# A change to a kernel

A Trainium2 kernel in raw Bass. Each change is traced through the code before it is run; then its result is given, and at the end why.

## The inputs

From the reference program:

~~~python
kernel_name = 'mk_gnn_ffn_d1_gnn_r8_20da40'
~~~

The reference program's inputs, by name, type and shape:

~~~text
x: float32 [1250, 512]
src: int32 [20000]
dst: int32 [20000]
edge_weight1: float32 [20000, 1]
L0_gnn_eps: float32 [4]
L0_gnn_We: float32 [4, 1, 512]
L0_gnn_be: float32 [4, 512]
L0_gnn_W1: float32 [4, 512, 512]
L0_gnn_b1: float32 [4, 512]
L0_gnn_gamma: float32 [4, 512]
L0_gnn_beta: float32 [4, 512]
L0_gnn_W2: float32 [4, 512, 512]
L0_gnn_b2: float32 [4, 512]
L0_ffn_gate_w: float32 [64, 512]
L0_ffn_w1: float32 [64, 512, 256]
L0_ffn_w3: float32 [64, 512, 256]
L0_ffn_w2: float32 [64, 256, 512]
L0_ffn_sw1: float32 [512, 512]
L0_ffn_sw3: float32 [512, 512]
L0_ffn_sw2: float32 [512, 512]
~~~

## The kernel

This version passes the check below. Parts that the changes do not touch are left out, as marked.

~~~python
import concourse.bass as bass
from concourse import mybir
from contextlib import ExitStack
F32, BF16 = mybir.dt.float32, mybir.dt.bfloat16
I32, U32 = mybir.dt.int32, mybir.dt.uint32
ALU = mybir.AluOpType
ACT = mybir.ActivationFunctionType
AX = mybir.AxisListType
P = 128
N, D, E, L = 1250, 512, 20000, 4
NT = -(-N // P)
NP = NT * P
LAST = N - (NT - 1) * P
KC = D // P
EP = 125
EC = E // EP
BN_EPS = LN_EPS = 1e-5
HB = NT // 2
HALF_MAX = (E - 1) // P + 1 + HB - 1
MAIN = [-(-E * HB * P // N // P) + HB // 2 + 1 + 3, -(-E * (N - HB * P) // N // P) + HB // 2 + 3]
MT = sum(MAIN)
RING = 8
assert MT % RING == 0
OVER = [HALF_MAX - m for m in MAIN]
OV0 = [MT + RING, MT + RING + OVER[0]]
COLS = MT + RING + sum(OVER)
B_AT = 1024
ROWS = 160
RROWS = ROWS * NT + 16
NX, KX, HX = 64, 2, 256
CAP = 1024
SCALE = 2.5
XOVER = (N * KX - 1) // P
XT = NX + XOVER
XC = HX // P
WR = 4
REC = 4
class Chain:
    def __init__(self, engine, sem):
        self.engine, self.sem, self.base, self.n = engine, sem, 0, 0
    def __call__(self, instruction):
        self.mark(instruction)
        self.wait()
    def mark(self, instruction):
        instruction.then_inc(self.sem, 1)
        self.n += 1
    def count(self):
        return self.base + self.n
    def wait(self):
        self.engine.wait_ge(self.sem, self.count())
    def enter(self, i, per):
        self.before, self.per = self.base + self.n, per
        self.base, self.n = self.before + i * per, 0
    def leave(self, rounds):
        assert self.n == self.per, (self.n, self.per)
        self.base, self.n = self.before + rounds * self.per, 0
def at_least(engine, sem, value):
    if not isinstance(value, int) or value > 0:
        engine.wait_ge(sem, value)
def build(nc, x, src, dst, ew, eps, We, be, W1, b1, gamma, beta, W2, b2,
          gate_w, xw1, xw3, xw2, sw1, sw3, sw2, out, scratch):
    xb_dram, rec_dram, xn_dram, tok_dram, y_dram = scratch
    with ExitStack() as ctx:
        def sb(name, shape, dt=F32):
            return ctx.enter_context(nc.sbuf_tensor(name, shape, dt))
        def sem(name):
            return ctx.enter_context(nc.semaphore(name))
        def inside(buffer, layout):
            at, views = 0, []
            for parts, dims, dt in layout:
                n = 1
                for d in dims:
                    n *= d
                v = buffer[0:parts, at:at + n]
                at += n
                if dt is not F32:
                    v = v.bitcast(dt)
                if len(dims) > 1:
                    names = "abcd"[:len(dims)]
                    v = v.rearrange(f"p ({' '.join(names)}) -> p {' '.join(names)}", **dict(zip(names, dims)))
                views.append(v)
            return views
        turned = sb("turned", [P, KC * NP])
        hidden_ = sb("hidden_", [P, KC * NP])
        flight = sb("flight", [P, RING * D])
        rows = sb("rows", [P, 3 * D])
# ... lines 87 to 92 left out
        [xres] = inside(turned, [(P, (NT, D), F32)])
        [w3s] = inside(mixed, [(P, (KC, D), F32)])
        [cmpx] = inside(rows, [(P, (XOVER, NX), F32)])
        srcE, dstE, ewE, buckI, buckE, slotF, slotT, slotI, recE, memb, cumu = inside(
            turned, [(EP, (EC,), t) for t in (I32, I32, F32, I32, F32, F32, F32, U32)]
            + [(EP, (EC, REC), F32), (EP, (NT, EC), F32), (EP, (NT, EC), F32)])
        vrow, brow, rrow, tmpc, padrec, vrow0 = inside(
            hidden_, [(P, (COLS,), F32)] * 4 + [(P, (P, REC), F32), (1, (COLS,), F32)])
        lg, both, run, pos, slotm, oh0 = inside(
            flight, [(P, (NT, NX), F32), (P, (NT, NX), F32), (P, (NT + 1, NX), F32)] + [(P, (NT, NX), F32)] * 3)
        oh = [oh0, sb("oh1", [P, NT, NX])]
        xeT, sg, hh, hT, ysb = inside(
            hidden_, [(P, (2, KC, P), F32), (P, (2, HX), F32), (P, (2, HX), F32), (P, (2, XC, P), F32), (P, (WR, D), F32)])
        ident = sb("ident", [P, P])
        below = sb("below", [P, P])
        ones = sb("ones", [P, P])
        zeros_h = sb("zeros_h", [P, D], BF16)
        lane = sb("lane", [P, P])
        vrows = sb("vrows", [3 * L * KC, P])
        vecs = sb("vecs", [P, 3, L, KC])
        zrow = sb("zrow", [P, EC])
        rowtot = sb("rowtot", [EP, NT])
        prior = sb("prior", [EP, NT])
        cnt = sb("cnt", [P, NT])
        cntI = sb("cntI", [P, NT], I32)
        tiles = sb("tiles", [P, NT])
        TS = sb("TS", [P, NT])
        Dd = sb("Dd", [P, NT + 1])
        DD = sb("DD", [P, NT])
        bankI = sb("bankI", [P, COLS], I32)
        NCH = -(-COLS // P)
        rowsel = sb("rowsel", [P, NCH], U32)
        idxT = sb("idxT", [P, COLS], U32)
        wT = sb("wT", [P, COLS])
        dloc = sb("dloc", [P, COLS])
        rec4 = sb("rec4", [EP, 4, REC])
# ... lines 129 to 152 left out
        flagI = sb("flagI", [1, 2], I32)
# ... lines 154 to 171 left out
        tokid = sb("tokid", [P, NT], I32)
# ... lines 173 to 185 left out
        ps = ctx.enter_context(nc.psum_tensor("ps", [P, 8, D], F32))
        s_idle = sem("idle")
        s_const = sem("constants")
        s_zro = sem("zero_bf16")
        s_ldx = sem("x_loaded")
        s_lde = sem("edges_loaded")
        s_padm = sem("pad_records_made")
        s_padw = sem("pad_records_stored")
        s_slot = sem("slots_known")
        s_rot = sem("row_totals_known")
        s_cntp = sem("counts_summed")
        s_rowp = sem("row_numbers_known")
        s_rowt = sem("row_numbers_turned")
        s_rsel = sem("row_numbers_ready")
        s_c4 = sem("pool_copies")
        s_scat = sem("records_scattered")
        s_rowg = sem("record_rows_gathered")
        s_plane = sem("record_planes_turned")
        s_tab = sem("tile_tables_ready")
# ... lines 205 to 212 left out
        s_ldv = sem("vectors_loaded")
# ... lines 214 to 253 left out
        s_scx = sem("tokens_scattered")
# ... lines 255 to 287 left out
        s_fin = sem("final_sum")
        def hold(engine, s, value):
            engine.wait_ge(s, value)
            engine.sem_inc(s_idle, 1)
        def halves(l):
            return [(h, sum(MAIN[:h]), MAIN[h] // RING, MAIN[h] % RING) for h in range(2)]
        block = ctx.enter_context(nc.Block())
        @block.sync
        def _(sp):
            xr = x[0:(NT - 1) * P, :].rearrange("(t p) d -> p t d", p=P)
            sp.dma_start(dstE[:, :], dst.rearrange("(p c) -> p c", p=EP)).then_inc(s_lde, 16)
            sp.dma_start(srcE[:, :], src.rearrange("(p c) -> p c", p=EP)).then_inc(s_lde, 16)
            sp.dma_start(ewE[:, :], ew.rearrange("(p c) o -> p (c o)", p=EP)).then_inc(s_lde, 16)
            for v, a in enumerate((b1, gamma, beta)):
                sp.dma_start(vrows[v * L * KC:(v + 1) * L * KC, :], a.rearrange("l (c p) -> (l c) p", p=P)).then_inc(s_ldv, 16)
            sp.wait_ge(s_const, 1)
            sp.dma_start(hin[:, 0:NT - 1, :], xr).then_inc(s_ldx, 16)
            sp.dma_start(hin[0:LAST, NT - 1, :], x[(NT - 1) * P:N, :]).then_inc(s_ldx, 16)
            sp.dma_start(epsb[:, :], eps.partition_broadcast(P)).then_inc(s_ldx, 16)
            sp.wait_ge(s_padm, 1)
            full = RROWS // P
            sp.dma_start(rec_dram[0:full * P, :].rearrange("(r p) c -> p r c", p=P),
                         padrec[:, :, :].rearrange("p a b -> p (a b)").unsqueeze(1).broadcast_to([P, full, P * REC])
                         ).then_inc(s_padw, 16)
            sp.dma_start(rec_dram[full * P:RROWS, :],
                         padrec[0:RROWS - full * P, :, :].rearrange("p a b -> p (a b)")).then_inc(s_padw, 16)
            sp.dma_start(gw[:, :], gate_w).then_inc(s_gw, 16)
            sp.wait_ge(s_ztab, 1)
            sp.dma_start(tok_dram.rearrange("(p j) o -> p (j o)", p=P), ztab[:, :]).then_inc(s_ztw, 16)
            def load_expert(e, k, done):
                sp.dma_start(w13[:, k, :, 0, :], xw1[bass.ds(e, 1), :, :].rearrange("o (p k) n -> (o p) k n", k=KC)).then_inc(done, 16)
                sp.dma_start(w13[:, k, :, 1, :], xw3[bass.ds(e, 1), :, :].rearrange("o (p k) n -> (o p) k n", k=KC)).then_inc(done, 16)
                sp.dma_start(w2e[:, k, :, :], xw2[bass.ds(e, 1), :, :].rearrange("o (p k) n -> (o p) k n", k=XC)).then_inc(done, 16)
            sp.wait_ge(s_zro, 1)
            sp.dma_start(y_dram[NX * P:XT * P, :].rearrange("(p t) (a c) -> p (t a) c", p=P, a=2),
                         zeros_h[:, :].bitcast(F32).unsqueeze(1).broadcast_to([P, XOVER * 2, D // 2])).then_inc(s_yz, 16)
            for e in range(WR):
                load_expert(e, e, s_w[e])
# ... lines 326 to 352 left out
            def store_y(j, k):
                at_least(sp, s_yc, j + 1)
                sp.dma_start(y_dram[bass.ds(j * P, P), :], ysb[:, k, :]).then_inc(s_ys[k], 16)
            def expert_traffic(j, k):
                sp.wait_ge(s_g2, j - WR + 1)
                load_expert(j, k, s_w[k])
                if not isinstance(j, int) or j > WR:
                    store_y(j - WR - 1, (k - 1) % WR)
# ... lines 361 to 371 left out
                def traffic(o):
                    at_least(sp, s_va, o * 3)
                    e = sp.value_load(eovI[0:1, bass.ds(o, 1)], min_val=0, max_val=NX - 1)
                    load_expert(e, 0, s_vw)
                    sp.wait_ge(s_va, o * 3 + 3)
                    sp.dma_start(y_dram[bass.ds((o + NX) * P, P), :], ysb[:, 0, :]).then_inc(s_vs, 16)
# ... lines 378 to 384 left out
            sp.wait_ge(s_out, 16 * NT)
        @block.gpsimd
        def _(pool):
            nc.gpsimd.memset(hin[:, NT - 1, :], 0.0).then_inc(s_const, 1)
            nc.gpsimd.memset(padrec[:, :, :], 0.0).then_inc(s_c4, 1)
            pool.wait_ge(s_c4, 1)
            nc.gpsimd.memset(padrec[:, :, 1], 65536.0).then_inc(s_padm, 1)
            nc.gpsimd.memset(ones[:, :], 1.0).then_inc(s_c4, 1)
            nc.gpsimd.memset(ident[:, :], 0.0).then_inc(s_c4, 1)
            pool.wait_ge(s_c4, 3)
            nc.gpsimd.affine_select(out=below[:, :], in_=ones[:, :], compare_op=ALU.is_gt, fill=0.0, base=0,
                                    pattern=[[1, P]], channel_multiplier=-1).then_inc(s_const, 1)
            nc.gpsimd.affine_select(out=ident[:, :], in_=ident[:, :], compare_op=ALU.not_equal, fill=1.0, base=0,
                                    pattern=[[-1, P]], channel_multiplier=1).then_inc(s_const, 1)
            nc.gpsimd.iota(lane[:, :], [[1, P]], base=0, channel_multiplier=0,
                           allow_small_or_imprecise_dtypes=True).then_inc(s_const, 1)
            for a, n, v in ((0, MAIN[0], 0), (MAIN[0], MAIN[1], B_AT), (MT, RING, 0),
                            (OV0[0], OVER[0], MAIN[0]), (OV0[1], OVER[1], B_AT + MAIN[1])):
                nc.gpsimd.iota(vrow[:, a:a + n], [[1, n]], base=v, channel_multiplier=0,
                               allow_small_or_imprecise_dtypes=True).then_inc(s_const, 1)
            nc.gpsimd.affine_select(out=valid[:, :], in_=ones[:, 0:1], compare_op=ALU.is_gt, fill=0.0, base=LAST,
                                    pattern=[[0, 1]], channel_multiplier=-1).then_inc(s_const, 1)
            nc.gpsimd.iota(tokid[:, :], [[P, NT]], base=0, channel_multiplier=1).then_inc(s_const, 1)
            pool.wait_ge(s_slot, 1)
            pool.wait_ge(s_padw, 32)
            recs = rec_dram.rearrange("r (e c) -> (r e) c", c=REC)
            def scatter(i):
                nc.gpsimd.tensor_copy(rec4[:, :, :], recE[:, bass.ds(i * 4, 4), :]).then_inc(s_c4, 1)
                nc.gpsimd.tensor_copy(idx4[:, :], slotI[:, bass.ds(i * 4, 4)]).then_inc(s_c4, 1)
                hold(pool, s_c4, i * 2 + 5)
                for k in range(4):
                    pool.indirect_dma_start(recs, bass.IndirectOffsetOnAxis(ap=idx4[:, k:k + 1], axis=0),
                                            rec4[:, k, :], None).then_inc(s_scat, 16)
            scatter(0)
            with pool.Fori(1, EC // 4) as i:
                hold(pool, s_scat, 64 * i)
                scatter(i)
            pool.wait_ge(s_rsel, NCH)
            pool.wait_ge(s_scat, 64 * (EC // 4))
            for c in range(NCH):
                n = min(P, COLS - c * P)
                pool.indirect_dma_start(ring[0:n, c, :], None, rec_dram,
                                        bass.IndirectOffsetOnAxis(ap=rowsel[0:n, c:c + 1], axis=0)).then_inc(s_rowg, 16)
            pool.wait_ge(s_tab, 1)
            needed = [pool.value_load(flagI[0:1, h:h + 1], min_val=0, max_val=HALF_MAX) for h in range(2)]
            with pool.Fori(0, L) as l:
                hold(pool, s_st, (l + 1) * NT * 16)
                def gather(t, k):
                    hold(pool, s_free, l * MT + t + 1)
                    pool.indirect_dma_start(ring[:, k, :], None, xb_dram,
                                            bass.IndirectOffsetOnAxis(ap=cur[:, k:k + 1], axis=0)).then_inc(s_g[k], 16)
                for h, first, groups, rest in halves(l):
# ... lines 437 to 441 left out
                    with pool.If(needed[h] > MAIN[h]):
                        with pool.Fori(0, OVER[h]) as o:
                            hold(pool, s_ou[h], l * OVER[h] + o + 1)
                            nc.gpsimd.tensor_copy(ovi[:, :], idxT[:, bass.ds(o + OV0[h], 1)]).then_inc(s_oi[h], 1)
                            hold(pool, s_oi[h], l * OVER[h] + o + 1)
                            pool.indirect_dma_start(ovx[:, :], None, xb_dram,
                                                    bass.IndirectOffsetOnAxis(ap=ovi[:, :], axis=0)).then_inc(s_og[h], 16)
            pool.wait_ge(s_ztw, 16)
            pool.wait_ge(s_tabx, 1)
            for k in range(KX):
                for t in range(NT):
                    n = min(P, N - t * P)
                    pool.indirect_dma_start(tok_dram, bass.IndirectOffsetOnAxis(ap=tabx[0:n, k, t:t + 1], axis=0),
                                            tokid[0:n, t:t + 1], None).then_inc(s_scx, 16)
            pool.wait_ge(s_tok, 16)
            pool.wait_ge(s_xnw, 16 * NT)
            def tokens(g):
                if not isinstance(g, int):
                    hold(pool, s_tx, g * WR)
                nc.gpsimd.tensor_copy(icur[:, :], tokT[:, bass.ds(g * WR, WR)]).then_inc(s_ic, 1)
                hold(pool, s_ic, g + 1)
                for k in range(WR):
                    pool.indirect_dma_start(xe[:, k, :], None, xn_dram,
                                            bass.IndirectOffsetOnAxis(ap=icur[:, k:k + 1], axis=0)).then_inc(s_xg[k], 16)
# ... lines 466 to 472 left out
                def over_tokens(o):
                    if not isinstance(o, int):
                        hold(pool, s_vp, o * 4)
                    nc.gpsimd.tensor_copy(icur[:, 0:1], tokT[:, bass.ds(o + NX, 1)]).then_inc(s_vi, 1)
                    hold(pool, s_vi, o + 1)
                    pool.indirect_dma_start(xe[:, 0, :], None, xn_dram,
                                            bass.IndirectOffsetOnAxis(ap=icur[:, 0:1], axis=0)).then_inc(s_vg, 16)
# ... lines 480 to 492 left out
        @block.scalar
        def _(act):
            chain = Chain(act, s_act)
            act.wait_ge(s_ln, 1)
            nc.scalar.activation(t1[:, :], t0[:, :], ACT.Sqrt).then_inc(s_lnq, 1)
            act.wait_ge(s_tab, 3)
            nc.scalar.copy(cur[:, :], idxT[:, 0:RING]).then_inc(s_first, 1)
            act.wait_ge(s_first, 1)
            act.sem_inc(s_free, RING)
            needed = [act.value_load(flagI[0:1, h:h + 1], min_val=0, max_val=HALF_MAX) for h in range(2)]
            with act.Fori(0, L) as l:
                def message(t, k):
                    act.wait_ge(s_y, (l * MT + t + 1) * 2)
                    nc.scalar.activation(ring[:, k, :], ring[:, k, :], ACT.Relu).then_inc(s_m, 1)
                    nc.scalar.copy(cur[:, k:k + 1], idxT[:, bass.ds(t + RING, 1)]).then_inc(s_m, 1)
                use = 0
                for h, first, groups, rest in halves(l):
# ... lines 510 to 555 left out
            def turned(j, k):
                act.wait_ge(s_tx, j + 1)
                at_least(act, s_g1, j - 1)
                nc.scalar.copy(xeT[:, k % 2, :, :].rearrange("p k n -> p (k n)"), ps[:, k % 2, :]).then_inc(s_xt, 1)
            def sigmoid(j, k):
                act.wait_ge(s_g1, j + 1)
                at_least(act, s_hh, j - 1)
                nc.scalar.activation(sg[:, k % 2, :], ps[:, 2 + k % 2, 0:HX], ACT.Sigmoid).then_inc(s_sig, 1)
            def result(j, k, turn):
                act.wait_ge(s_g2, j + 1)
                at_least(act, s_ys[k], turn * 16)
                nc.scalar.copy(ysb[:, k, :], ps[:, 6 + k % 2, :]).then_inc(s_yc, 1)
            def step(g, k):
                j = g * WR + k
                static = isinstance(j, int)
                if not static or j < NX:
                    sigmoid(j, k)
                if not static or j + 1 < NX:
                    turned(j + 1, (k + 1) % WR)
                if not static or j >= 2:
                    result(j - 2, (k - 2) % WR, g + (k - 2) // WR)
# ... lines 577 to 588 left out
                def over_act(o):
                    act.wait_ge(s_vp, o * 4 + 1)
                    nc.scalar.copy(xeT[:, 0, :, :].rearrange("p k n -> p (k n)"), ps[:, 0, :]).then_inc(s_va, 1)
                    act.wait_ge(s_vp, o * 4 + 2)
                    nc.scalar.activation(sg[:, 0, :], ps[:, 2, 0:HX], ACT.Sigmoid).then_inc(s_va, 1)
                    act.wait_ge(s_vp, o * 4 + 4)
                    at_least(act, s_vs, o * 16)
                    nc.scalar.copy(ysb[:, 0, :], ps[:, 6, :]).then_inc(s_va, 1)
# ... lines 597 to 600 left out
        def _(dve):
            chain = Chain(dve, s_dve)
            V = nc.vector
            def rsqrt_step():
                chain(V.reciprocal(t1[:, :], t1[:, :]))
                chain(V.tensor_tensor(t2[:, :], t1[:, :], t1[:, :], ALU.mult))
                chain(V.tensor_tensor(t2[:, :], t2[:, :], t0[:, :], ALU.mult))
                chain(V.tensor_scalar(t2[:, :], t2[:, :], -0.5, 1.5, ALU.mult, ALU.add))
                chain(V.tensor_tensor(t1[:, :], t1[:, :], t2[:, :], ALU.mult))
            V.memset(zeros_h[:, :], 0.0).then_inc(s_zro, 1)
            V.memset(ztab[:, :], 0).then_inc(s_ztab, 1)
            chain(V.memset(zrow[:, :], 0.0))
            dve.wait_ge(s_lde, 48)
            chain.mark(V.memset(recE[:, :, 3], 0.0))
            chain.mark(V.tensor_copy(recE[:, :, 0], srcE[:, :]))
            chain.mark(V.tensor_copy(recE[:, :, 1], dstE[:, :]))
            chain.mark(V.tensor_copy(recE[:, :, 2], ewE[:, :]))
            chain(V.tensor_scalar(buckI[:, :], dstE[:, :], 7, None, ALU.arith_shift_right))
            chain(V.tensor_copy(buckE[:, :], buckI[:, :]))
            for b in range(NT):
                chain(V.tensor_scalar(memb[:, b, :], buckE[:, :], float(b), None, ALU.is_equal))
                chain(V.tensor_tensor_scan(cumu[:, b, :], memb[:, b, :], zrow[0:EP, :], 0.0, ALU.add, ALU.add))
            V.tensor_copy(rowtot[:, :], cumu[:, :, EC - 1]).then_inc(s_rot, 1)
            dve.wait_ge(s_cntp, 2)
            chain(V.tensor_copy(prior[:, :], ps[0:EP, 0, 0:NT]))
            chain(V.tensor_copy(cnt[:, :], ps[:, 1, 0:NT]))
            for b in range(NT):
                chain(V.tensor_scalar(slotT[:, :], cumu[:, b, :], prior[:, b:b + 1], float(b * ROWS * P - 1), ALU.add, ALU.add))
                chain(V.tensor_tensor(slotT[:, :], slotT[:, :], memb[:, b, :], ALU.mult))
                if b == 0:
                    chain(V.tensor_copy(slotF[:, :], slotT[:, :]))
                else:
                    chain(V.tensor_tensor(slotF[:, :], slotF[:, :], slotT[:, :], ALU.add))
            V.tensor_copy(slotI[:, :], slotF[:, :]).then_inc(s_slot, 1)
            chain(V.tensor_scalar(tiles[:, :], cnt[:, :], float(P - 1), None, ALU.add))
            chain(V.tensor_copy(cntI[:, :], tiles[:, :]))
            chain(V.tensor_scalar(cntI[:, :], cntI[:, :], 7, None, ALU.arith_shift_right))
            chain(V.tensor_copy(tiles[:, :], cntI[:, :]))
            for h in range(2):
                s = slice(h * HB, (h + 1) * HB)
                chain(V.tensor_tensor_scan(TS[:, s], tiles[:, s], zrow[:, 0:HB], float(h * B_AT), ALU.add, ALU.add))
            chain(V.tensor_scalar(flagI[0:1, 0:1], TS[0:1, HB - 1:HB], 0.0, None, ALU.add))
            chain(V.tensor_scalar(flagI[0:1, 1:2], TS[0:1, NT - 1:NT], float(-B_AT), None, ALU.add))
            chain(V.tensor_tensor(TS[:, :], TS[:, :], tiles[:, :], ALU.subtract))
            chain(V.memset(Dd[:, 0:1], 0.0))
            dve.wait_ge(s_const, 9)
            chain(V.scalar_tensor_tensor(Dd[:, 1:NT + 1], lane[:, 0:NT], float(ROWS), TS[:, :], ALU.mult, ALU.subtract))
            chain(V.tensor_tensor(DD[:, :], Dd[:, 1:NT + 1], Dd[:, 0:NT], ALU.subtract))
            chain(V.tensor_scalar(brow[:, :], vrow[:, :], 0.0, -1.0, ALU.mult, ALU.add))
            chain(V.tensor_copy(rrow[:, :], vrow[:, :]))
            for b in range(NT):
                chain(V.scalar_tensor_tensor(brow[:, :], vrow[:, :], TS[:, b:b + 1], brow[:, :], ALU.is_ge, ALU.add))
                chain(V.tensor_scalar(tmpc[:, :], vrow[:, :], TS[:, b:b + 1], DD[:, b:b + 1], ALU.is_ge, ALU.mult))
                chain(V.tensor_tensor(rrow[:, :], rrow[:, :], tmpc[:, :], ALU.add))
            V.tensor_copy(vrow0[:, :], rrow[0:1, :]).then_inc(s_rowp, 1)
            dve.wait_ge(s_rowt, 1)
            for c in range(NCH):
                n = min(P, COLS - c * P)
                V.tensor_copy(rowsel[0:n, c:c + 1], ps[0:n, 2, c:c + 1]).then_inc(s_rsel, 1)
            chain(V.tensor_scalar(tmpc[:, :], vrow[:, :], float(B_AT), float(-HB), ALU.is_ge, ALU.mult))
            chain(V.tensor_tensor(tmpc[:, :], tmpc[:, :], brow[:, :], ALU.add))
            V.tensor_copy(bankI[:, :], tmpc[:, :]).then_inc(s_tab, 1)
            dve.wait_ge(s_ldx, 48)
            for t in range(NT):
                chain(V.bn_stats(st[:, t, :], hin[:, t, :]))
                chain(V.bn_aggr(mv[:, t, :], st[:, t, :]))
            V.tensor_scalar(t0[:, :], mv[:, :, 1], LN_EPS, None, ALU.add).then_inc(s_ln, 1)
            dve.wait_ge(s_lnq, 1)
            rsqrt_step()
            for t in range(NT):
                chain(V.tensor_scalar(xs[:, t, :], hin[:, t, :], mv[:, t, 0:1], t1[:, t:t + 1], ALU.subtract, ALU.mult))
            chain(V.tensor_scalar(epsb[:, :], epsb[:, :], 1.0, None, ALU.add))
            dve.wait_ge(s_plane, 1)
            V.tensor_copy(idxT[:, :], ps[:, 0, 0:COLS]).then_inc(s_tab, 1)
            chain(V.tensor_copy(wT[:, :], ps[:, 2, 0:COLS]))
            V.scalar_tensor_tensor(dloc[:, :], brow[:, :], float(-P), ps[:, 1, 0:COLS], ALU.mult, ALU.add).then_inc(s_tab, 1)
            dve.wait_ge(s_tab, 3)
            dve.wait_ge(s_vt, 1)
            chain(V.tensor_copy(vecs[:, :, :, :].rearrange("p v l c -> p (v l c)"), ps[:, 7, 0:3 * L * KC]))
# ... lines 680 to 692 left out
                def edges(t, k, turn):
                    dve.wait_ge(s_g[k], (l * (MT // RING) + turn + 1) * 16)
                    V.tensor_scalar(oneh[:, k, :], lane[:, :], dloc[:, bass.ds(t, 1)], None, ALU.is_equal).then_inc(s_y, 1)
                    V.scalar_tensor_tensor(ring[:, k, :], web[:, :], wT[:, bass.ds(t, 1)], ring[:, k, :],
                                           ALU.mult, ALU.add).then_inc(s_y, 1)
# ... lines 698 to 779 left out
            def shared(u):
                q, c = divmod(u, KC)
                v = h1T[:, c, q * 320:(q + 1) * 320]
                dve.wait_ge(s_ssg, u + 1)
                chain(V.tensor_tensor(v, shsig[:, u % 2, :], ps[:, 4 + u % 2 * 2, 0:320], ALU.mult))
                V.tensor_tensor(v, v, ps[:, 5 + u % 2 * 2, 0:320], ALU.mult).then_inc(s_shh, 1)
# ... lines 786 to 835 left out
            def hidden(j, k):
                dve.wait_ge(s_sig, j + 1)
                at_least(dve, s_th, j - 1)
                V.tensor_tensor(hh[:, k % 2, :], sg[:, k % 2, :], ps[:, 2 + k % 2, 0:HX], ALU.mult).then_inc(s_hm, 1)
                dve.wait_ge(s_hm, j + 1)
                V.tensor_tensor(hh[:, k % 2, :], hh[:, k % 2, :], ps[:, 2 + k % 2, HX:2 * HX], ALU.mult).then_inc(s_hh, 1)
            def hidden_turned(j, k):
                dve.wait_ge(s_th, j + 1)
                at_least(dve, s_g2, j - 1)
                hold(dve, s_th, j + 1)
                V.tensor_copy(hT[:, k % 2, :, :].rearrange("p k n -> p (k n)"), ps[:, 4 + k % 2, 0:XC * P]).then_inc(s_ht, 1)
            def step(g, k):
                j = g * WR + k
                static = isinstance(j, int)
                if not static or j < NX:
                    hidden(j, k)
                if not static or 1 <= j <= NX:
                    hidden_turned(j - 1, (k - 1) % WR)
# ... lines 854 to 869 left out
            for u in range(KX * NT):
# ... lines 871 to 875 left out
                last = V.scalar_tensor_tensor(xs[0:n, t, :], ring[0:n, u % RING, :], gate[0:n, k, t:t + 1], xs[0:n, t, :],
                                              ALU.mult, ALU.add)
                last.then_inc(s_fa2, 1)
                if k:
                    dve.wait_ge(s_fa2, u + 1)
                    dve.sem_inc(s_fa, 1)
        @block.tensor
        def _(pe):
            T = nc.tensor
            pe.wait_ge(s_rot, 1)
            pe.wait_ge(s_const, 4)
            T.matmul(ps[0:EP, 0, 0:NT], below[0:EP, 0:EP], rowtot[:, :], start=True, stop=True).then_inc(s_cntp, 1)
            T.matmul(ps[:, 1, 0:NT], ones[0:EP, :], rowtot[:, :], start=True, stop=True).then_inc(s_cntp, 1)
            pe.wait_ge(s_rowp, 1)
            for c in range(NCH):
                n = min(P, COLS - c * P)
                last = T.matmul(ps[0:n, 2, c:c + 1], vrow0[0:1, c * P:c * P + n], ones[0:1, 0:1], start=True, stop=True)
            last.then_inc(s_rowt, 1)
            pe.wait_ge(s_rowg, 16 * NCH)
            pe.wait_ge(s_rsel, NCH)
            for f in range(3):
                for c in range(NCH):
                    n = min(P, COLS - c * P)
                    last = T.transpose(ps[:, f, c * P:c * P + n], ring[0:n, c, :].rearrange("p (e f) -> p f e", f=REC)[:, f, :],
                                       ident[0:n, 0:n])
            last.then_inc(s_plane, 1)
            pe.wait_ge(s_ldv, 48)
            T.transpose(ps[:, 7, 0:3 * L * KC], vrows[:, :], ident[0:3 * L * KC, 0:3 * L * KC]).then_inc(s_vt, 1)
            pe.wait_ge(s_gw, 16)
            for k in range(KC):
# ... lines 906 to 913 left out
                def clear(h):
                    for b in range(HB):
                        if h == 1:
                            pe.wait_ge(s_hin, 1 + l * NT + b + 1)
                        T.matmul(ps[:, b, :], zeros_h[:, 0:P], zeros_h[:, :], start=True, stop=False, skip_group_check=True)
                def add(t, k):
                    bank = pe.value_load(bankI[0:1, bass.ds(t, 1)], min_val=0, max_val=HB - 1)
                    pe.wait_ge(s_m, (l * MT + t + 1) * 2)
                    T.matmul(ps[:, bass.ds(bank, 1), :], oneh[:, k, :], ring[:, k, :], start=False, stop=False,
                             skip_group_check=True).then_inc(s_free, 1)
                use = 0
                def freed(u):
                    if u < 3:
                        pe.wait_ge(s_rd, 10 + (l * NT) + (u - 3 + 1 + 0) + 0)
                    elif u - 3 < 26:
                        pe.wait_ge(s_ra, l * 26 + u - 3 + 1)
                    else:
                        pe.wait_ge(s_rd, 10 + l * NT + u - 3 - 26 + 1)
# ... lines 932 to 987 left out
            def shared_up(u):
                q, c = divmod(u, KC)
                at_least(pe, s_shh, u - 1)
                for v, w in ((4, w1s), (5, w3s)):
                    for k in range(KC):
                        last = T.matmul(ps[:, v + u % 2 * 2, 0:320], w[:, k, c * P:(c + 1) * P], hinT[:, k, q * 320:(q + 1) * 320],
                                        start=k == 0, stop=k == KC - 1)
                last.then_inc(s_sp, 1)
# ... lines 996 to 1012 left out
            def turn_x(k):
                for c in range(KC):
                    last = T.transpose(ps[:, k % 2, c * P:(c + 1) * P],
                                       xe[:, k, :].rearrange("p (d k) -> p k d", k=KC)[:, c, :], ident[:, :])
                return last
            def up(k):
                for c in range(KC):
                    last = T.matmul(ps[:, 2 + k % 2, :], xeT[:, k % 2, c, :], w13[:, k, c, :, :].rearrange("p a n -> p (a n)"),
                                    start=c == 0, stop=c == KC - 1)
                return last
            def turn_h(k):
                for c in range(XC):
                    last = T.transpose(ps[:, 4 + k % 2, c * P:(c + 1) * P],
                                       hh[:, k % 2, :].rearrange("p (d k) -> p k d", k=XC)[:, c, :], ident[:, :])
                return last
            def down(k):
                for c in range(XC):
                    last = T.matmul(ps[:, 6 + k % 2, :], hT[:, k % 2, c, :], w2e[:, k, c, :], start=c == 0, stop=c == XC - 1)
                return last
            def turned(j, k, turn):
                pe.wait_ge(s_xg[k], (turn + 1) * 16)
                at_least(pe, s_xt, j - 1)
                turn_x(k).then_inc(s_tx, 1)
# ... lines 1036 to 1074 left out
CH_LAYER = 16 + 4 + 7
_INS = ["x", "src", "dst", "edge_weight1", "L0_gnn_eps", "L0_gnn_We", "L0_gnn_be", "L0_gnn_W1", "L0_gnn_b1",
        "L0_gnn_gamma", "L0_gnn_beta", "L0_gnn_W2", "L0_gnn_b2", "L0_ffn_gate_w", "L0_ffn_w1", "L0_ffn_w3",
        "L0_ffn_w2", "L0_ffn_sw1", "L0_ffn_sw3", "L0_ffn_sw2"]
def kernel(**inputs):
# ... lines 1080 to 1084 left out
    for name in _INS:
        a = np.ascontiguousarray(inputs[name])
        arrays[f"in_{name}"] = a
        args.append(nc.dram_tensor(f"in_{name}", a.shape, mybir.dt.from_np(a.dtype), kind="ExternalInput").ap())
    out = nc.dram_tensor("out", (N, D), F32, kind="ExternalOutput").ap()
    scratch = [nc.dram_tensor("x_rows", (NP, D), F32).ap(), nc.dram_tensor("records", (RROWS, P * REC), F32).ap(),
               nc.dram_tensor("token_rows", (NP, D), F32).ap(), nc.dram_tensor("token_table", (P * XT, 1), I32).ap(),
               nc.dram_tensor("expert_rows", (XT * P, D), F32).ap()]
# ... lines 1093 to 1095 left out
~~~

## The check

Each version is built for the chip and then run in the instruction-level simulator with its race detector on. The run must end, and the outputs must be finite and agree with the reference within bounds. A version can fail by a data race, a semaphore race, a deadlock, NaN or inf, wrong values, a read of memory that it has not written, or a refusal by the build. The simulator fills memory that was never written with NaN and refuses most reads of bytes that still belong to an earlier tile. The race detector takes semaphore waits and drains, with what follows from them, as order. Queue order serves between TensorE's matmuls and transposes, except in the row-tile case below; on another engine it does not order a compute instruction's write after an earlier compute instruction's read, whatever the distance. It also counts as data races, when nothing orders them, two engines on one PSUM bank and 32-partition quadrant, reads included; two matmuls from different row tiles of one tiling mode into one bank and quadrant; and two Pool instructions in which different Q7 cores both read or both write the same 16 partitions, the cores being counted from each operand's start partition. A wait on an engine's compute instruction covers its earlier compute instructions. Most reads of SBUF or PSUM bytes last written under another tensor's name are refused, padding included.

## Change 1, to the kernel above

~~~diff
--- before.py
+++ after.py
@@ -25,8 +25,11 @@
 OV0 = [MT + RING, MT + RING + OVER[0]]
 COLS = MT + RING + sum(OVER)
 B_AT = 1024
-ROWS = 160
-RROWS = ROWS * NT + 16
+FULL = -(-E // P)
+RROWS = FULL + 1
+PADP = 32
+PADS = RROWS * P - E
+assert PADS % PADP == 0
 NX, KX, HX = 64, 2, 256
 CAP = 1024
 SCALE = 2.5
@@ -93,11 +96,12 @@
         [xres] = inside(turned, [(P, (NT, D), F32)])
         [w3s] = inside(mixed, [(P, (KC, D), F32)])
         [cmpx] = inside(rows, [(P, (XOVER, NX), F32)])
-        srcE, dstE, ewE, buckI, buckE, slotF, slotT, slotI, recE, memb, cumu = inside(
-            turned, [(EP, (EC,), t) for t in (I32, I32, F32, I32, F32, F32, F32, U32)]
-            + [(EP, (EC, REC), F32), (EP, (NT, EC), F32), (EP, (NT, EC), F32)])
-        vrow, brow, rrow, tmpc, padrec, vrow0 = inside(
-            hidden_, [(P, (COLS,), F32)] * 4 + [(P, (P, REC), F32), (1, (COLS,), F32)])
+        srcE, ewE, slotF, slotT, slotI, recE, memb, cumu = inside(
+            turned, [(EP, (EC,), t) for t in (I32, F32, F32, F32, U32)]
+            + [(EP, (EC, REC), F32), (EP, (NT + 1, EC), F32), (EP, (NT, EC), F32)])
+        vrow, brow, tmpc, padrec = inside(
+            hidden_, [(P, (COLS,), F32)] * 3 + [(PADP, (PADS // PADP, REC), F32)])
+        dstE, buckI, buckE = inside(rows, [(EP, (EC + 1,), t) for t in (I32, I32, F32)])
         lg, both, run, pos, slotm, oh0 = inside(
             flight, [(P, (NT, NX), F32), (P, (NT, NX), F32), (P, (NT + 1, NX), F32)] + [(P, (NT, NX), F32)] * 3)
         oh = [oh0, sb("oh1", [P, NT, NX])]
@@ -111,10 +115,14 @@
         vrows = sb("vrows", [3 * L * KC, P])
         vecs = sb("vecs", [P, 3, L, KC])
         zrow = sb("zrow", [P, EC])
-        rowtot = sb("rowtot", [EP, NT])
+        rowtot = sb("rowtot", [EP, NT + 1])
         prior = sb("prior", [EP, NT])
-        cnt = sb("cnt", [P, NT])
-        cntI = sb("cntI", [P, NT], I32)
+        cnt = sb("cnt", [P, NT + 1])
+        upto = sb("upto", [P, NT])
+        start = sb("start", [P, NT])
+        rowI = sb("rowI", [P, 2, NT], I32)
+        row01 = sb("row01", [P, 2, NT])
+        unsI = sb("unsI", [1, 1], I32)
         tiles = sb("tiles", [P, NT])
         TS = sb("TS", [P, NT])
         Dd = sb("Dd", [P, NT + 1])
@@ -122,6 +130,10 @@
         bankI = sb("bankI", [P, COLS], I32)
         NCH = -(-COLS // P)
         rowsel = sb("rowsel", [P, NCH], U32)
+        colid = sb("colid", [P, NCH])
+        vcol = sb("vcol", [P, NCH])
+        tcol = sb("tcol", [P, NCH])
+        ccol = sb("ccol", [P, NCH, NT])
         idxT = sb("idxT", [P, COLS], U32)
         wT = sb("wT", [P, COLS])
         dloc = sb("dloc", [P, COLS])
@@ -186,18 +198,22 @@
         ps = ctx.enter_context(nc.psum_tensor("ps", [P, 8, D], F32))
         s_idle = sem("idle")
         s_const = sem("constants")
+        s_colid = sem("column_numbers")
         s_zro = sem("zero_bf16")
         s_ldx = sem("x_loaded")
+        s_ldd = sem("destinations_loaded")
         s_lde = sem("edges_loaded")
         s_padm = sem("pad_records_made")
-        s_padw = sem("pad_records_stored")
+        s_rec = sem("records_made")
+        s_recw = sem("records_stored")
         s_slot = sem("slots_known")
         s_rot = sem("row_totals_known")
         s_cntp = sem("counts_summed")
-        s_rowp = sem("row_numbers_known")
-        s_rowt = sem("row_numbers_turned")
+        s_uns = sem("order_known")
         s_rsel = sem("row_numbers_ready")
+        s_pc = sem("pool_constants")
         s_c4 = sem("pool_copies")
+        s_gen = sem("dve_slots_chain")
         s_scat = sem("records_scattered")
         s_rowg = sem("record_rows_gathered")
         s_plane = sem("record_planes_turned")
@@ -295,22 +311,25 @@
         @block.sync
         def _(sp):
             xr = x[0:(NT - 1) * P, :].rearrange("(t p) d -> p t d", p=P)
-            sp.dma_start(dstE[:, :], dst.rearrange("(p c) -> p c", p=EP)).then_inc(s_lde, 16)
+            sp.dma_start(dstE[:, 0:EC], dst.rearrange("(p c) -> p c", p=EP)).then_inc(s_ldd, 16)
+            sp.wait_ge(s_const, 1)
+            sp.dma_start(dstE[0:EP - 1, EC:EC + 1], dst.rearrange("(p c) -> p c", p=EP)[1:EP, 0:1],
+                         allow_slow_non_contiguous=True).then_inc(s_ldd, 16)
             sp.dma_start(srcE[:, :], src.rearrange("(p c) -> p c", p=EP)).then_inc(s_lde, 16)
             sp.dma_start(ewE[:, :], ew.rearrange("(p c) o -> p (c o)", p=EP)).then_inc(s_lde, 16)
-            for v, a in enumerate((b1, gamma, beta)):
-                sp.dma_start(vrows[v * L * KC:(v + 1) * L * KC, :], a.rearrange("l (c p) -> (l c) p", p=P)).then_inc(s_ldv, 16)
-            sp.wait_ge(s_const, 1)
+            sp.wait_ge(s_const, 2)
             sp.dma_start(hin[:, 0:NT - 1, :], xr).then_inc(s_ldx, 16)
             sp.dma_start(hin[0:LAST, NT - 1, :], x[(NT - 1) * P:N, :]).then_inc(s_ldx, 16)
             sp.dma_start(epsb[:, :], eps.partition_broadcast(P)).then_inc(s_ldx, 16)
+            flat = rec_dram.rearrange("r c -> (r c)")
             sp.wait_ge(s_padm, 1)
-            full = RROWS // P
-            sp.dma_start(rec_dram[0:full * P, :].rearrange("(r p) c -> p r c", p=P),
-                         padrec[:, :, :].rearrange("p a b -> p (a b)").unsqueeze(1).broadcast_to([P, full, P * REC])
-                         ).then_inc(s_padw, 16)
-            sp.dma_start(rec_dram[full * P:RROWS, :],
-                         padrec[0:RROWS - full * P, :, :].rearrange("p a b -> p (a b)")).then_inc(s_padw, 16)
+            sp.dma_start(flat[E * REC:RROWS * P * REC].rearrange("(p c) -> p c", p=PADP),
+                         padrec[:, :, :].rearrange("p a b -> p (a b)")).then_inc(s_recw, 16)
+            sp.wait_ge(s_rec, 4)
+            sp.dma_start(flat[0:E * REC].rearrange("(p c) -> p c", p=EP),
+                         recE[:, :, :].rearrange("p a b -> p (a b)")).then_inc(s_recw, 16)
+            for v, a in enumerate((b1, gamma, beta)):
+                sp.dma_start(vrows[v * L * KC:(v + 1) * L * KC, :], a.rearrange("l (c p) -> (l c) p", p=P)).then_inc(s_ldv, 16)
             sp.dma_start(gw[:, :], gate_w).then_inc(s_gw, 16)
             sp.wait_ge(s_ztab, 1)
             sp.dma_start(tok_dram.rearrange("(p j) o -> p (j o)", p=P), ztab[:, :]).then_inc(s_ztw, 16)
@@ -385,13 +404,16 @@
             sp.wait_ge(s_out, 16 * NT)
         @block.gpsimd
         def _(pool):
+            nc.gpsimd.memset(dstE[:, EC:EC + 1], 1 << 20).then_inc(s_const, 1)
             nc.gpsimd.memset(hin[:, NT - 1, :], 0.0).then_inc(s_const, 1)
-            nc.gpsimd.memset(padrec[:, :, :], 0.0).then_inc(s_c4, 1)
-            pool.wait_ge(s_c4, 1)
+            nc.gpsimd.memset(padrec[:, :, :], 0.0).then_inc(s_pc, 1)
+            nc.gpsimd.memset(recE[:, :, 3], 0.0).then_inc(s_rec, 1)
+            nc.gpsimd.memset(ones[:, :], 1.0).then_inc(s_pc, 1)
+            nc.gpsimd.memset(ident[:, :], 0.0).then_inc(s_pc, 1)
+            pool.wait_ge(s_pc, 3)
             nc.gpsimd.memset(padrec[:, :, 1], 65536.0).then_inc(s_padm, 1)
-            nc.gpsimd.memset(ones[:, :], 1.0).then_inc(s_c4, 1)
-            nc.gpsimd.memset(ident[:, :], 0.0).then_inc(s_c4, 1)
-            pool.wait_ge(s_c4, 3)
+            nc.gpsimd.iota(colid[:, :], [[P, NCH]], base=0, channel_multiplier=1,
+                           allow_small_or_imprecise_dtypes=True).then_inc(s_colid, 1)
             nc.gpsimd.affine_select(out=below[:, :], in_=ones[:, :], compare_op=ALU.is_gt, fill=0.0, base=0,
                                     pattern=[[1, P]], channel_multiplier=-1).then_inc(s_const, 1)
             nc.gpsimd.affine_select(out=ident[:, :], in_=ident[:, :], compare_op=ALU.not_equal, fill=1.0, base=0,
@@ -405,22 +427,25 @@
             nc.gpsimd.affine_select(out=valid[:, :], in_=ones[:, 0:1], compare_op=ALU.is_gt, fill=0.0, base=LAST,
                                     pattern=[[0, 1]], channel_multiplier=-1).then_inc(s_const, 1)
             nc.gpsimd.iota(tokid[:, :], [[P, NT]], base=0, channel_multiplier=1).then_inc(s_const, 1)
-            pool.wait_ge(s_slot, 1)
-            pool.wait_ge(s_padw, 32)
+            pool.wait_ge(s_uns, 1)
+            pool.wait_ge(s_recw, 32)
             recs = rec_dram.rearrange("r (e c) -> (r e) c", c=REC)
+            unsorted = pool.value_load(unsI[0:1, 0:1], min_val=0, max_val=E)
             def scatter(i):
                 nc.gpsimd.tensor_copy(rec4[:, :, :], recE[:, bass.ds(i * 4, 4), :]).then_inc(s_c4, 1)
                 nc.gpsimd.tensor_copy(idx4[:, :], slotI[:, bass.ds(i * 4, 4)]).then_inc(s_c4, 1)
-                hold(pool, s_c4, i * 2 + 5)
+                hold(pool, s_c4, i * 2 + 2)
                 for k in range(4):
                     pool.indirect_dma_start(recs, bass.IndirectOffsetOnAxis(ap=idx4[:, k:k + 1], axis=0),
                                             rec4[:, k, :], None).then_inc(s_scat, 16)
-            scatter(0)
-            with pool.Fori(1, EC // 4) as i:
-                hold(pool, s_scat, 64 * i)
-                scatter(i)
-            pool.wait_ge(s_rsel, NCH)
-            pool.wait_ge(s_scat, 64 * (EC // 4))
+            with pool.If(unsorted > 0):
+                pool.wait_ge(s_slot, 1)
+                scatter(0)
+                with pool.Fori(1, EC // 4) as i:
+                    hold(pool, s_scat, 64 * i)
+                    scatter(i)
+                pool.wait_ge(s_scat, 64 * (EC // 4))
+            pool.wait_ge(s_rsel, 1)
             for c in range(NCH):
                 n = min(P, COLS - c * P)
                 pool.indirect_dma_start(ring[0:n, c, :], None, rec_dram,
@@ -446,6 +471,7 @@
                             hold(pool, s_oi[h], l * OVER[h] + o + 1)
                             pool.indirect_dma_start(ovx[:, :], None, xb_dram,
                                                     bass.IndirectOffsetOnAxis(ap=ovi[:, :], axis=0)).then_inc(s_og[h], 16)
+            pool.wait_ge(s_const, 12)
             pool.wait_ge(s_ztw, 16)
             pool.wait_ge(s_tabx, 1)
             for k in range(KX):
@@ -493,6 +519,11 @@
         @block.scalar
         def _(act):
             chain = Chain(act, s_act)
+            act.wait_ge(s_ldd, 32)
+            nc.scalar.copy(recE[:, :, 1], dstE[:, 0:EC]).then_inc(s_rec, 1)
+            act.wait_ge(s_lde, 32)
+            nc.scalar.copy(recE[:, :, 0], srcE[:, :]).then_inc(s_rec, 1)
+            nc.scalar.copy(recE[:, :, 2], ewE[:, :]).then_inc(s_rec, 1)
             act.wait_ge(s_ln, 1)
             nc.scalar.activation(t1[:, :], t0[:, :], ACT.Sqrt).then_inc(s_lnq, 1)
             act.wait_ge(s_tab, 3)
@@ -610,56 +641,59 @@
             V.memset(zeros_h[:, :], 0.0).then_inc(s_zro, 1)
             V.memset(ztab[:, :], 0).then_inc(s_ztab, 1)
             chain(V.memset(zrow[:, :], 0.0))
-            dve.wait_ge(s_lde, 48)
-            chain.mark(V.memset(recE[:, :, 3], 0.0))
-            chain.mark(V.tensor_copy(recE[:, :, 0], srcE[:, :]))
-            chain.mark(V.tensor_copy(recE[:, :, 1], dstE[:, :]))
-            chain.mark(V.tensor_copy(recE[:, :, 2], ewE[:, :]))
+            dve.wait_ge(s_colid, 1)
+            chain(V.tensor_copy(vcol[:, :], colid[:, :]))
+            shift = 0
+            for a, v in ((MAIN[0], B_AT), (MT, 0), (OV0[0], MAIN[0]), (OV0[1], B_AT + MAIN[1])):
+                chain(V.tensor_scalar(tcol[:, :], colid[:, :], float(a), float(v - a - shift), ALU.is_ge, ALU.mult))
+                chain(V.tensor_tensor(vcol[:, :], vcol[:, :], tcol[:, :], ALU.add))
+                shift = v - a
+            dve.wait_ge(s_ldd, 32)
             chain(V.tensor_scalar(buckI[:, :], dstE[:, :], 7, None, ALU.arith_shift_right))
             chain(V.tensor_copy(buckE[:, :], buckI[:, :]))
             for b in range(NT):
-                chain(V.tensor_scalar(memb[:, b, :], buckE[:, :], float(b), None, ALU.is_equal))
-                chain(V.tensor_tensor_scan(cumu[:, b, :], memb[:, b, :], zrow[0:EP, :], 0.0, ALU.add, ALU.add))
-            V.tensor_copy(rowtot[:, :], cumu[:, :, EC - 1]).then_inc(s_rot, 1)
+                chain.mark(V.tensor_scalar(memb[:, b, :], buckE[:, 0:EC], float(b), None, ALU.is_equal))
+            chain(V.tensor_tensor(memb[:, NT, :], buckE[:, 0:EC], buckE[:, 1:EC + 1], ALU.is_gt))
+            V.tensor_reduce(rowtot[:, :], memb[:, :, :], AX.X, ALU.add).then_inc(s_rot, 1)
             dve.wait_ge(s_cntp, 2)
-            chain(V.tensor_copy(prior[:, :], ps[0:EP, 0, 0:NT]))
-            chain(V.tensor_copy(cnt[:, :], ps[:, 1, 0:NT]))
-            for b in range(NT):
-                chain(V.tensor_scalar(slotT[:, :], cumu[:, b, :], prior[:, b:b + 1], float(b * ROWS * P - 1), ALU.add, ALU.add))
-                chain(V.tensor_tensor(slotT[:, :], slotT[:, :], memb[:, b, :], ALU.mult))
-                if b == 0:
-                    chain(V.tensor_copy(slotF[:, :], slotT[:, :]))
-                else:
-                    chain(V.tensor_tensor(slotF[:, :], slotF[:, :], slotT[:, :], ALU.add))
-            V.tensor_copy(slotI[:, :], slotF[:, :]).then_inc(s_slot, 1)
-            chain(V.tensor_scalar(tiles[:, :], cnt[:, :], float(P - 1), None, ALU.add))
-            chain(V.tensor_copy(cntI[:, :], tiles[:, :]))
-            chain(V.tensor_scalar(cntI[:, :], cntI[:, :], 7, None, ALU.arith_shift_right))
-            chain(V.tensor_copy(tiles[:, :], cntI[:, :]))
+            chain(V.tensor_copy(cnt[:, :], ps[:, 1, 0:NT + 1]))
+            V.tensor_copy(unsI[:, :], cnt[0:1, NT:NT + 1]).then_inc(s_uns, 1)
+            chain(V.tensor_tensor_scan(upto[:, :], cnt[:, 0:NT], zrow[:, 0:NT], 0.0, ALU.add, ALU.add))
+            chain(V.tensor_tensor(start[:, :], upto[:, :], cnt[:, 0:NT], ALU.subtract))
+            chain.mark(V.tensor_copy(rowI[:, 0, :], start[:, :]))
+            chain(V.tensor_scalar(rowI[:, 1, :], upto[:, :], -1.0, None, ALU.add))
+            chain(V.tensor_scalar(rowI[:, :, :], rowI[:, :, :], 7, None, ALU.arith_shift_right))
+            chain(V.tensor_copy(row01[:, :, :], rowI[:, :, :]))
+            chain(V.scalar_tensor_tensor(tiles[:, :], row01[:, 1, :], 1.0, row01[:, 0, :], ALU.add, ALU.subtract))
             for h in range(2):
                 s = slice(h * HB, (h + 1) * HB)
                 chain(V.tensor_tensor_scan(TS[:, s], tiles[:, s], zrow[:, 0:HB], float(h * B_AT), ALU.add, ALU.add))
-            chain(V.tensor_scalar(flagI[0:1, 0:1], TS[0:1, HB - 1:HB], 0.0, None, ALU.add))
+            chain.mark(V.tensor_scalar(flagI[0:1, 0:1], TS[0:1, HB - 1:HB], 0.0, None, ALU.add))
             chain(V.tensor_scalar(flagI[0:1, 1:2], TS[0:1, NT - 1:NT], float(-B_AT), None, ALU.add))
+            chain.mark(V.memset(Dd[:, 0:1], 0.0))
             chain(V.tensor_tensor(TS[:, :], TS[:, :], tiles[:, :], ALU.subtract))
-            chain(V.memset(Dd[:, 0:1], 0.0))
-            dve.wait_ge(s_const, 9)
-            chain(V.scalar_tensor_tensor(Dd[:, 1:NT + 1], lane[:, 0:NT], float(ROWS), TS[:, :], ALU.mult, ALU.subtract))
+            chain(V.tensor_tensor(Dd[:, 1:NT + 1], row01[:, 0, :], TS[:, :], ALU.subtract))
             chain(V.tensor_tensor(DD[:, :], Dd[:, 1:NT + 1], Dd[:, 0:NT], ALU.subtract))
-            chain(V.tensor_scalar(brow[:, :], vrow[:, :], 0.0, -1.0, ALU.mult, ALU.add))
-            chain(V.tensor_copy(rrow[:, :], vrow[:, :]))
-            for b in range(NT):
-                chain(V.scalar_tensor_tensor(brow[:, :], vrow[:, :], TS[:, b:b + 1], brow[:, :], ALU.is_ge, ALU.add))
-                chain(V.tensor_scalar(tmpc[:, :], vrow[:, :], TS[:, b:b + 1], DD[:, b:b + 1], ALU.is_ge, ALU.mult))
-                chain(V.tensor_tensor(rrow[:, :], rrow[:, :], tmpc[:, :], ALU.add))
-            V.tensor_copy(vrow0[:, :], rrow[0:1, :]).then_inc(s_rowp, 1)
-            dve.wait_ge(s_rowt, 1)
-            for c in range(NCH):
-                n = min(P, COLS - c * P)
-                V.tensor_copy(rowsel[0:n, c:c + 1], ps[0:n, 2, c:c + 1]).then_inc(s_rsel, 1)
-            chain(V.tensor_scalar(tmpc[:, :], vrow[:, :], float(B_AT), float(-HB), ALU.is_ge, ALU.mult))
-            chain(V.tensor_tensor(tmpc[:, :], tmpc[:, :], brow[:, :], ALU.add))
-            V.tensor_copy(bankI[:, :], tmpc[:, :]).then_inc(s_tab, 1)
+            cols = [P, NCH, NT]
+            chain(V.tensor_tensor(ccol[:, :, :], vcol[:, :].unsqueeze(2).broadcast_to(cols),
+                                  TS[:, :].unsqueeze(1).broadcast_to(cols), ALU.is_ge))
+            chain(V.tensor_tensor(ccol[:, :, :], ccol[:, :, :], DD[:, :].unsqueeze(1).broadcast_to(cols), ALU.mult))
+            chain(V.tensor_reduce(tcol[:, :], ccol[:, :, :], AX.X, ALU.add))
+            chain(V.tensor_tensor(tcol[:, :], tcol[:, :], vcol[:, :], ALU.add))
+            V.tensor_scalar(rowsel[:, :], tcol[:, :], float(FULL), None, ALU.min).then_inc(s_rsel, 1)
+            unsorted = dve.value_load(unsI[0:1, 0:1], min_val=0, max_val=E)
+            with dve.If(unsorted > 0):
+                slots = Chain(dve, s_gen)
+                slots(V.tensor_tensor(prior[:, :], ps[0:EP, 0, 0:NT], start[0:EP, :], ALU.add))
+                for b in range(NT):
+                    slots(V.tensor_tensor_scan(cumu[:, b, :], memb[:, b, :], zrow[0:EP, :], 0.0, ALU.add, ALU.add))
+                    slots(V.tensor_scalar(slotT[:, :], cumu[:, b, :], prior[:, b:b + 1], -1.0, ALU.add, ALU.add))
+                    slots(V.tensor_tensor(slotT[:, :], slotT[:, :], memb[:, b, :], ALU.mult))
+                    if b == 0:
+                        slots(V.tensor_copy(slotF[:, :], slotT[:, :]))
+                    else:
+                        slots(V.tensor_tensor(slotF[:, :], slotF[:, :], slotT[:, :], ALU.add))
+                V.tensor_copy(slotI[:, :], slotF[:, :]).then_inc(s_slot, 1)
             dve.wait_ge(s_ldx, 48)
             for t in range(NT):
                 chain(V.bn_stats(st[:, t, :], hin[:, t, :]))
@@ -670,6 +704,13 @@
             for t in range(NT):
                 chain(V.tensor_scalar(xs[:, t, :], hin[:, t, :], mv[:, t, 0:1], t1[:, t:t + 1], ALU.subtract, ALU.mult))
             chain(V.tensor_scalar(epsb[:, :], epsb[:, :], 1.0, None, ALU.add))
+            dve.wait_ge(s_const, 11)
+            chain(V.tensor_scalar(brow[:, :], vrow[:, :], 0.0, -1.0, ALU.mult, ALU.add))
+            for b in range(NT):
+                chain(V.scalar_tensor_tensor(brow[:, :], vrow[:, :], TS[:, b:b + 1], brow[:, :], ALU.is_ge, ALU.add))
+            chain(V.tensor_scalar(tmpc[:, :], vrow[:, :], float(B_AT), float(-HB), ALU.is_ge, ALU.mult))
+            chain(V.tensor_tensor(tmpc[:, :], tmpc[:, :], brow[:, :], ALU.add))
+            V.tensor_copy(bankI[:, :], tmpc[:, :]).then_inc(s_tab, 1)
             dve.wait_ge(s_plane, 1)
             V.tensor_copy(idxT[:, :], ps[:, 0, 0:COLS]).then_inc(s_tab, 1)
             chain(V.tensor_copy(wT[:, :], ps[:, 2, 0:COLS]))
@@ -883,16 +924,10 @@
         def _(pe):
             T = nc.tensor
             pe.wait_ge(s_rot, 1)
-            pe.wait_ge(s_const, 4)
-            T.matmul(ps[0:EP, 0, 0:NT], below[0:EP, 0:EP], rowtot[:, :], start=True, stop=True).then_inc(s_cntp, 1)
-            T.matmul(ps[:, 1, 0:NT], ones[0:EP, :], rowtot[:, :], start=True, stop=True).then_inc(s_cntp, 1)
-            pe.wait_ge(s_rowp, 1)
-            for c in range(NCH):
-                n = min(P, COLS - c * P)
-                last = T.matmul(ps[0:n, 2, c:c + 1], vrow0[0:1, c * P:c * P + n], ones[0:1, 0:1], start=True, stop=True)
-            last.then_inc(s_rowt, 1)
+            pe.wait_ge(s_const, 5)
+            T.matmul(ps[0:EP, 0, 0:NT], below[0:EP, 0:EP], rowtot[:, 0:NT], start=True, stop=True).then_inc(s_cntp, 1)
+            T.matmul(ps[:, 1, 0:NT + 1], ones[0:EP, :], rowtot[:, :], start=True, stop=True).then_inc(s_cntp, 1)
             pe.wait_ge(s_rowg, 16 * NCH)
-            pe.wait_ge(s_rsel, NCH)
             for f in range(3):
                 for c in range(NCH):
                     n = min(P, COLS - c * P)
~~~

### Trace

1. Hunks in order.
- Constants: `FULL`=157, `RROWS`=158, `PADS`=158·128−20000=224, 7 pad records on each of 32 partitions.
- Views: `memb` gains plane NT; `padrec` shrinks; `dstE`, `buckI`, `buckE` move into `rows` with 161 columns.
- New tensors `upto`, `start`, `rowI`, `row01`, `unsI`, `colid`, `vcol`, `tcol`, `ccol`; `rowtot` and `cnt` get 11 columns.
- Semaphores: new `s_colid`, `s_ldd`, `s_rec`, `s_recw`, `s_uns`, `s_pc`, `s_gen`; gone `s_padw`, `s_rowp`, `s_rowt`.
- SP: two `dstE` loads, direct store of `recE` and `padrec` to `rec_dram`.
- Pool: new memsets, `colid` iota, scatter under `If(unsorted > 0)`, `s_const` 12.
- Act: three copies into `recE`.
- DVE: `rowsel` computed from `vcol`, slots under an `If`, `brow` and `bankI` moved later.
- PE: `s_const` 5, 11-column matmul, bank 2 matmuls and the `s_rsel` wait removed.

2. Sizes. HB=5; MAIN[0]=80+2+1+3=86; MAIN[1]: 12200000//1250=9760, negated floor by 128 gives 77, plus 5 is 82. MT=168, HALF_MAX=161, OVER=[75,79], OV0=[176,251], COLS=330, NCH=3. `turned` holds 5120 floats; new use is 800+640+1760+1600=4800. `rows` holds 1536; use is 483. Both fit.

3. `s_const` order on Pool: `dstE` memset 1, `hin` 2, `below` 3, `ident` 4, `lane` 5, five `vrow` iotas 6 to 10, `valid` 11, `tokid` 12. SP waits 1 before overwriting `dstE[0:124, EC]` and 2 before the `hin` load. PE's 5 covers `below`, `ident` and the earlier `ones`. DVE's 11 covers `vrow`, `lane`, `valid`. All increments come from Pool, and 12 is the total. Do waits on `s_const` in the left-out lines carry old numbers? Those lines are left out. DVE has passed 11 and PE 5 before them, so a stale lower value would add nothing there.

4. Pool neighbours. The `padrec` zero memset, `ones` and `ident` give `s_pc`=3, waited before `padrec[:, :, 1]` is overwritten. That wait also covers the `recE[:, :, 3]` memset issued before `ones` and `ident`. All operands start at partition 0, so each 16 partitions stay with the same Q7 core. `s_c4` now starts at 0: scatter i adds two, so `i * 2 + 2` is 2 for i=0 and 80 for i=39. The count agrees.

5. `recE` writers: Pool column 3, Act columns 1, 0, 2, after `s_ldd` 32 and `s_lde` 32. Each of those semaphores has exactly two DMAs, so 32 is the full count. `s_rec` is raised by two engines, but the only wait is 4, the total, so no different set of increments meets it. Could interleaved columns count as overlap? The byte sets are disjoint (column c is bytes 4c to 4c+3 of each 16). The earlier kernel had one engine here, so this cross-engine pattern is new; it holds if the detector works on exact bytes.

6. `dstE` reads. DVE reads all 161 columns after `s_ldd` 32. Element [124,160] is written only by the Pool memset; SP waited `s_const` 1 before the second DMA, so order follows through `s_ldd`. `1 << 20` shifted by 7 is 8192, never below a bucket. `memb[:, NT, :]` flags descents between consecutive buckets, including across partitions. The `chain.mark` writes go to disjoint planes and the following `chain(...)` waits for all before `tensor_reduce`.

7. `rec_dram`. Two stores to disjoint ranges: 80000 floats and 896 floats (32×28). Pool waits `s_recw` 32 before scatter or gather. All 158 rows are written. The scatter rewrites slots 0 to 19999 as a permutation, slot = prior + cumu − 1, reading from SBUF `recE`. `s_scat` ends at 2560, waited inside the `If`.

8. `unsI`. Written at `.then_inc(s_uns, 1)`. Pool waits `s_uns` before its `value_load`. DVE's own `value_load` has no `s_uns` wait; does something cover it? The next `chain(...)` waits on a later DVE instruction, which covers earlier ones by the stated rule. The `rowsel` instruction just before touches other bytes. `cnt` is read after its own chain wait.

9. Removed `pe.wait_ge(s_rsel, NCH)`. PE transposes write banks 0 to 2 after `s_rowg` 48. DVE reads bank 1 (`cnt`) before `rowsel`; Pool waits `s_rsel` 1, gathers, PE waits `s_rowg`: ordered. DVE reads bank 0 inside its `If`, after `rowsel`. In that branch Pool waits `s_slot`, raised after that read, before the gathers; both branches test the same `unsI`. The PE write into bank 0 is therefore ordered on both paths. The DVE reads follow `s_cntp` 2.

10. Values. `vcol` shifts: at 86 add 938 (1024); at 168 total −168 (0); at 176 total −90 (86); at 251 total 855 (1106). These match the `vrow` iotas. `tcol` = v + sum of DD over b with v ≥ TS[b], which telescopes to row0[b] + v − TS[b]. A boundary row is fetched by both neighbouring buckets; foreign records give `dloc` outside 0 to 127 and match no lane. An empty bucket gives tiles 0 or 1, harmless. Columns beyond a half's last tile use bucket 4 or 9: rows past bucket 4 hold later buckets, masked; rows past the end clamp to 157, all padding with dst 65536 and src 0. TS is monotone since half 0 needs at most 161 < 1024. `rowsel` rows beyond COLS are finite and unread (`n`=74 for c=2). With about 2048 edges per bucket, half 0 needs about 85 tiles; any excess goes to the overflow path.

11. Moved `bankI`. `s_tab` 1 is still `bankI`, so Pool's `flagI` load is covered; 2 and 3 unchanged. `brow` is read by `dloc` after chain waits. Later reuse of `rows` and `turned` is in left-out lines; Act's reads of `dstE` finish before `s_rec` 4, which precedes the SP queue's later DMAs and, via `s_recw`, `s_rowg`, `s_plane`, also DVE.

12. Operands. Broadcast inputs with step 0 start at partition 0, same quadrant. Float to I32 and U32 outputs hold exact integers. Act reads int32 below 2^24. The `prior` add takes one PSUM input. The one-element DMA carries `allow_slow_non_contiguous=True`, 124 descriptors. Deadlock: SP waits `s_rec` 4 on loads already issued; DVE needs `s_ldx`, issued earlier; no cycle appears.

13. Weighing. No certain fault is found. Remaining risks, in order: a build refusal of a new operand form, overlap counted on the `recE` columns, an unseen reuse of `rows`. The riskiest access is the DVE read of `ps[0:EP, 0, 0:NT]` inside the `If` against the PE transposes, closed by `pool.wait_ge(s_slot, 1)`. The forecast is a pass.

Verdict before the run: it passes the check (chance of passing: 72 in 100).

### Result

The version passed the check.

## Why change 1 passed

A near version failed with a data race:

~~~text
RaceCondition: Single-core race (core 0)
READ(tokid) without proper synchronization with prior op WRITE(tokid) which is Pool instruction #23, but this READ is only synchronized with Pool instructions through #22. The current op is SDMA packets on SWDGE queue 0 (qPoolDynamic) engines 0,1,2,3,4,5,6,7,8,9,10,11,12,13,14,15 (#675 on engine 0).
Prior Instruction I-442 :  PL Iota out=[dt.int32@tokid_set:[[10, 128], [1, 10]]] pattern=[[128, 10]] base=0 channel_multiplier=1  update:S[constants]++1
[cut]
~~~

From that version to this one:

~~~diff
--- before.py
+++ after.py
@@ -472,4 +472,5 @@
                             pool.indirect_dma_start(ovx[:, :], None, xb_dram,
                                                     bass.IndirectOffsetOnAxis(ap=ovi[:, :], axis=0)).then_inc(s_og[h], 16)
+            pool.wait_ge(s_const, 12)
             pool.wait_ge(s_ztw, 16)
             pool.wait_ge(s_tabx, 1)
~~~

The weakest place is `tokid`. Pool writes it with `nc.gpsimd.iota(tokid[:, :], ...)`, the twelfth increment of `s_const`. The token scatter reads it much later as a DMA source, `tokid[0:n, t:t + 1]`.

The printed lines of the original kernel have no wait for this iota by name. It was covered by `hold(pool, s_c4, i * 2 + 5)` in an unconditional `scatter(0)`. The deciding rule comes from the check: a wait on an engine's compute instruction covers its earlier compute instructions. The change moves that hold under `with pool.If(unsorted > 0):`, so the cover is lost when the branch is skipped. `pool.wait_ge(s_const, 12)` restores it on both paths.

The near version lacks only that line. Its message says `WRITE(tokid)` is Pool instruction #23, while the DMA read is synchronized only through #22. Instruction #22 is likely the `valid` select, increment 11, reached through `dve.wait_ge(s_const, 11)` and `pool.wait_ge(s_tab, 1)`. The race also suggests that `unsorted` was 0, because a taken branch would have covered #23. The `If` bodies were therefore likely not run.

The Trainium skill, "GPSIMD Engine Reference", agrees with the message: completion gates only what waits on the instruction's semaphore and does not hold back the next Pool instruction. The simulator pass settles nothing about the chip.

The trace in hindsight. The trace missed the deciding risk. Step 3 counted `tokid` as increment 12 but never followed it to the DMA read, and no step noticed that the covering `s_c4` hold became conditional. Steps 3, 8 and 9 closed other real orderings.

Step 13 named the bank 0 read inside the `If` as riskiest. That branch was likely not run, so this read and step 7's scatter rest on reading alone. Steps 3 and 11 rested partly on left-out lines. The result settles three doubts for the simulator: the build accepts the new operand forms, the interleaved `recE` columns are not counted as overlap, and the reuse of `rows` raises no fault.

To carry over. When a change moves a block under an `If`, list the waits that move with it and every earlier write on that engine that they covered, then check that each later reader is still ordered when the branch is skipped. A DMA issued from the Pool queue that reads a Pool-written tensor needs a wait that covers the writer, or an explicit drain on Pool after the writer.
